# A change to a kernel

A Trainium2 kernel in raw Bass. Each change is traced through the code before it is run; then its result is given, and at the end why.

## The inputs

From the reference program:

~~~python
kernel_name = 'mk_prb_d2_jaxref_r8_2739e7'
~~~

The reference program's inputs, by name, type and shape:

~~~text
L0_attn_hidden_states: float32 [4, 512, 256]
L0_attn_w_qkv: float32 [768, 256]
L0_attn_b_qkv: float32 [768]
L0_attn_w_out: float32 [256, 256]
L0_attn_b_out: float32 [256]
L0_ffn_gate_weight: float32 [16, 256]
L0_ffn_w_gate: float32 [16, 256, 176]
L0_ffn_w_up: float32 [16, 256, 176]
L0_ffn_w_down: float32 [16, 176, 256]
L0_ffn_ws_gate: float32 [256, 352]
L0_ffn_ws_up: float32 [256, 352]
L0_ffn_ws_down: float32 [352, 256]
L1_attn_w_qkv: float32 [384, 256]
L1_attn_b_qkv: float32 [384]
L1_attn_w_out: float32 [256, 256]
L1_attn_b_out: float32 [256]
L1_ffn_W1: float32 [7, 256, 256]
L1_ffn_Wg: float32 [7, 256, 256]
L1_ffn_W2: float32 [7, 256, 256]
L1_ffn_Ws1: float32 [256, 256]
L1_ffn_Wsg: float32 [256, 256]
L1_ffn_Ws2: float32 [256, 256]
L1_ffn_gate_w: float32 [256, 7]
L1_ffn_gate_b: float32 [7]
L1_ffn_biases: float32 [7]
~~~

## The kernel

This version passes the check below. Parts that the changes do not touch are left out, as marked.

~~~python
import concourse.bass as bass
from concourse import mybir
from contextlib import ExitStack
P = 128
B, S, H = 4, 512, 256
T = B * S
TT = T // P
KH = H // P
QT = S // P
E0, TOP0, F0, FS0 = 16, 4, 176, 352
E1, TOP1, F1 = 7, 3, 256
NE, TOP, F = (E0, E1), (TOP0, TOP1), (F0, F1)
# ... lines 13 to 22 left out
NFS0, NFS1 = 3, F1 // P
NG, R, HD = 8, 4, 8
# ... lines 25 to 33 left out
def program(nc, x_in, aw0_in, aw1_in, ws0_in, moe0_in, moe1_in, pad_in, const_in, bias_in, out):
# ... lines 35 to 37 left out
    with ctx:
# ... lines 39 to 63 left out
        xt_hi = [place(f"xt_hi{l}", c, [P, KH, T], f32r) for l, c in enumerate((xt0, xt1))]
        xt_lo = [place(f"xt_lo{l}", c + 4096, [P, KH, T], f32r) for l, c in enumerate((xt0, xt1))]
        xn = [place(f"xn{l}", c, [P, TT, HX]) for l, c in enumerate((xn0, xn1))]
# ... lines 67 to 82 left out
        ws_raw = place("ws_raw", M, [P, NFS0, WD])
        w_shared = [[place(f"wsh0_{f}", work0 + 2 * WD * f, [P, 2, WD], f32r) for f in range(NFS0)],
                    [place(f"wsh1_{f}", c, [P, 2, WD], f32r) for f, c in enumerate((xt1 + 8192, on1 + 4104))]]
# ... lines 86 to 91 left out
        xb = [place(f"xb{l}", a, [P, 2, 2, HX]) for l, (a, c) in enumerate(two)]
        xbh = [place(f"xbh{l}", a + 1032, [P, 2, 2 * KH, P], f32r) for l, (a, c) in enumerate(two)]
        xbl = [place(f"xbl{l}", a + 2056, [P, 2, 2 * KH, P], f32r) for l, (a, c) in enumerate(two)]
        sgb = [place(f"sgb{l}", a, [P, 2, F1]) for l, a in enumerate(hidden)]
        hb = [place(f"hb{l}", a + 512, [P, 2, F1]) for l, a in enumerate(hidden)]
        hbh = [place(f"hbh{l}", c, [P, 2, 2 * KH, P], f32r) for l, (a, c) in enumerate(two)]
        hbl = [place(f"hbl{l}", c + 1024, [P, 2, 2 * KH, P], f32r) for l, (a, c) in enumerate(two)]
        yb = [place(f"yb{l}", c + 2048, [P, 2, 2, H]) for l, (a, c) in enumerate(two)]
        yg = [[place(f"yg{l}_{b}", c, [P, TOP[l], QT, H]) for b, c in enumerate(at)] for l, at in
              enumerate(((xt1, xt1 + 8192, on1, M + 15872), [M + TOP[1] * QT * H * b for b in range(B)]))]
        shared = (work0 + 4608, M + 12288)
        hs_hi = [place(f"hs_hi{l}", c, [P, 4, S], f32r) for l, c in enumerate(shared)]
        hs_lo = [place(f"hs_lo{l}", c + 2048, [P, 4, S], f32r) for l, c in enumerate(shared)]
        sgs = [place(f"sgs{l}", c + 4096, [P, 2, S]) for l, c in enumerate(shared)]
        hhs = [place(f"hhs{l}", c + 5120, [P, 2, S]) for l, c in enumerate(shared)]
        psum = ctx.enter_context(nc.psum_tensor("psum", [P, 8, 512], f32))
        ident = const[:, 0:P]
        low = [const[:, P + 1:P + 1 + E0 * E0], const[:, P + 1 + E0 * E0:CF0 - R]]
        max_rows = const[:, CF0 - R:CF0]
        before, ones = const[:, CF0:CF0 + P], const[:, CF0 + P:CF0 + 2 * P]
# ... lines 112 to 134 left out
        def attention_weights(l, aw, nq, ng):
            take = carve(awr[l])
            a = [take(aw), take(aw)]
            q0, o0 = KH * ng, KH * ng + KH * nq
            return [(w[:, q0:o0].rearrange("p (k n) -> p k n", k=KH),
                     w[:, o0:aw].rearrange("p (k n) -> p k n", k=KH),
                     [w[:, k * ng:k * ng + P] for k in range(KH)]) for w in a], take
        (w0_hi, w0_lo), _ = attention_weights(0, AW0, 3 * H, E0)
# ... lines 143 to 163 left out
        ot = tf(S)
# ... lines 165 to 173 left out
        a_pj, a_hi, a_lo, a_vt, a_vx = sem("a_pj"), sem("a_hi"), sem("a_lo"), sem("a_vt"), sem("a_vx")
# ... lines 175 to 177 left out
        f_gu, f_s, f_h, f_hi, f_lo, f_dn, f_y = (sem(n) for n in ("f_gu", "f_s", "f_h", "f_hi", "f_lo", "f_dn", "f_y"))
# ... lines 179 to 193 left out
        def tiles(l, n):
            return n + l * B * NFS0
# ... lines 196 to 205 left out
        b_pj, b_kv, b_hi, b_lo, b_vt, b_va = (sem(n) for n in ("b_pj", "b_kv", "b_hi", "b_lo", "b_vt", "b_va"))
        b_qd, b_kd, b_sn, b_mx = (sem(n) for n in ("b_qd", "b_kd", "b_sn", "b_mx"))
        b_m1, b_m2, b_mt, b_qm, b_st, b_ex = (sem(n) for n in ("b_m1", "b_m2", "b_mt", "b_qm", "b_st", "b_ex"))
        b_km = sem("b_km")
        b_pv, b_ot, b_ox, b_rc, b_on, b_nt = (sem(n) for n in ("b_pv", "b_ot", "b_ox", "b_rc", "b_on", "b_nt"))
        b_nh, b_nl, b_o, b_y = (sem(n) for n in ("b_nh", "b_nl", "b_o", "b_y"))
        xg = [nc.dram_tensor(f"xg{l}", (ROWS[l], HX), f32, kind="Internal").ap() for l in range(2)]
        yk = [nc.dram_tensor(f"yk{l}", (TOP[l] * T + PAD, H), f32, kind="Internal").ap() for l in range(2)]
        block = ctx.enter_context(nc.Block())
        SPLIT_A0, SPLIT_A1 = 1, 3
        BY_DVE = (5, 6, 7, 8, 10, 12, 14, 15)
        def low_ready(engine, e):
            if e in BY_DVE:
                engine.wait_ge(w_dve, BY_DVE.index(e) + 1)
            else:
                engine.wait_ge(w_pool, sum(n not in BY_DVE for n in range(e + 1)))
        def chunk(n):
            if n < E1 * KH:
                w = wexp[1][:, n * 2 * WD:(n + 1) * 2 * WD]
                return w[:, 0:WD], w[:, WD:2 * WD]
            return w_shared[1][n - E1 * KH][:, 0, :], w_shared[1][n - E1 * KH][:, 1, :]
        def expert0(e):
# ... lines 228 to 233 stand in the diff
            never = QT * R
            if s == NG + 1:
                return {"maxima": 1, "project": never, "values": 4, "outputs": 14}
            if following and NG - 3 <= s < NG:
                return {"maxima": 1, "project": 13, "values": never, "outputs": 11}
            return {"maxima": 1, "project": never, "values": never, "outputs": 14}
        @block.sync
        def _(sp):
            for b in range(B):
                sp.dma_start(x[:, b * QT:(b + 1) * QT, :],
                             x_in[b * S:(b + 1) * S, :].rearrange("(p t) h -> p t h", t=QT)).then_inc(s_x[b], 16)
            sp.dma_start(const[:], const_in).then_inc(s_c, 16)
            sp.dma_start(bias[:], bias_in).then_inc(s_c, 16)
            sp.dma_start(raw0[:], aw0_in).then_inc(s_raw, 16)
            sp.dma_start(ws_raw[:], ws0_in.rearrange("(f p) c -> p f c", p=P)).then_inc(m_ws, 16)
            sp.wait_ge(s_split, SPLIT_A0)
            for l in range(2):
                n = ROWS[l] // PAD
                sp.dma_start(xg[l].rearrange("(n p) h -> n p h", p=PAD),
                             pad_in[l * PAD:(l + 1) * PAD, :].unsqueeze(0).broadcast_to([n, PAD, HX])).then_inc(m_init, 16)
            def load_expert(e):
                if e >= 3:
                    low_ready(sp, e - 3)
                sp.dma_start(stage0[:, e % 3, :], moe0_in[e * P:(e + 1) * P, :]).then_inc(w_raw[e % 3], 16)
            def load_pair(l, j):
                if j >= 2:
                    sp.wait_ge(m_tx, pairs(l, j - 1))
                    sp.wait_ge(m_ix, pairs(l, j - 1))
                sp.dma_start(xb[l][:, j % 2], xg[l][j * 2 * P:(j + 1) * 2 * P, :].rearrange("(n p) h -> p n h", p=P)
                             ).then_inc(m_xb[j % 2], 16)
            def load_results(l, b, k):
                r = k * T + b * S
                sp.dma_start(yg[l][b][:, k], yk[l][r:r + S, :].rearrange("(p t) h -> p t h", t=QT)).then_inc(m_yg[b], 16)
            for e in range(8):
                load_expert(e)
            sp.wait_ge(m_scat, scattered(0, 16 * TT * TOP0))
            load_pair(0, 0)
# ... lines 271 to 277 stand in the diff
                    load_expert(e)
                if j == 12:
                    low_ready(sp, 13)
                    low_ready(sp, E0 - 1)
                    sp.dma_start(raw1[0][:], aw1_in[:, 0:AWA]).then_inc(s_raw, 16)
                    sp.dma_start(raw1[1][:], aw1_in[:, AWA:AW1]).then_inc(s_raw, 16)
            sp.wait_ge(s_split, SPLIT_A1)
            for i in range(2):
                sp.wait_ge(m_st[i], pairs_by_two(0, 32, NPAIR[0] // 2))
            for b in range(B):
                load_results(0, b, 0)
                load_results(0, b, 1)
            def stack_keys(u):
                b, g = u // NG, u % NG
                if g == 0:
                    sp.wait_ge(b_lo, 3 * b + (2 if b else 1))
                if u:
                    sp.wait_ge(b_kd, u * R * 16)
                if u < 4:
                    sp.wait_ge(b_km, u + 3)
                else:
                    sp.wait_ge(b_st, 2 * QT * (u - 3))
                for r in range(R):
# ... lines 301 to 346 left out
        def _(pool):
# ... lines 348 to 379 left out
                pool.wait_ge(m_y, pairs(l, j + 1))
                for i in range(2):
                    nc.gpsimd.indirect_dma_start(yk[l], bass.IndirectOffsetOnAxis(ap=dest[:, j % 8, i:i + 1], axis=0),
                                                 yb[l][:, j % 2, i, :], None).then_inc(m_st[j % 2], 16)
            def low_expert(e):
                w, r = expert0(e), stage0[:, e % 3, :]
                pool.wait_ge(w_hi, e + 1)
                down = slice(WR0 - H, WR0)
                nc.gpsimd.tensor_tensor(w[:, down], r[:, down], w[:, down].bitcast(f32), ALU.subtract)
                nc.gpsimd.tensor_tensor(w[:, WR0:WE0], r[:, 0:WE0 - WR0], w[:, 0:WE0 - WR0].bitcast(f32),
                                        ALU.subtract).then_inc(w_pool, 1)
            def add_results(b):
                pool.wait_ge(m_yg[b], 16 * (TOP0 + TOP1))
                nc.gpsimd.tensor_tensor(yg[1][b][:, 1], yg[1][b][:, 1], yg[1][b][:, 2], ALU.add).then_inc(m_ps, 1)
            for f in range(NFS0):
                pool.wait_ge(m_wsh, f + 1)
                nc.gpsimd.tensor_tensor(w_shared[0][f][:, 1, :], ws_raw[:, f, :], w_shared[0][f][:, 0, :].bitcast(f32),
                                        ALU.subtract).then_inc(m_wsl, 1)
            pool.wait_ge(s_c, 32)
            early = {0: 0, 20: 1, 24: 2, 44: 3, 48: 4}
            for n in range(TT * TOP0):
                if n in early:
# ... lines 402 to 409 stand in the diff
                    low_expert(e)
                if j == 2:
                    pool.wait_ge(a_y, B + 1)
                if 2 <= j < 2 + TT:
                    add_bias(0, j - 2)
                if j == 18:
                    for i, c in enumerate((slice(0, AWA), slice(AWA, AW1))):
                        pool.wait_ge(s_wh, 2 + i)
                        nc.gpsimd.tensor_tensor(awr[1][:, AW1 + c.start:AW1 + c.stop], raw1[i][:],
                                                awr[1][:, c].bitcast(f32), ALU.subtract).then_inc(s_split, 1)
            for b in range(B):
                root(1, b)
            for b in range(B):
                for g in range(NG):
                    pool.wait_ge(b_mt, b * NG + g + 1)
                    u = b * NG + g - 12
                    if 0 <= u < TT:
                        for i in range(TOP1):
                            dispatch(1, u * TOP1 + i)
            for j in range(NPAIR[1]):
                results(1, j)
                if j == 2:
# ... lines 432 to 437 left out
        def _(pe):
            def mm3(o, w_hi, w_lo, x_hi, x_lo, first, last):
                nc.tensor.matmul(o, w_hi, x_hi, start=first, stop=False)
                nc.tensor.matmul(o, w_hi, x_lo, start=False, stop=False)
                return nc.tensor.matmul(o, w_lo, x_hi, start=False, stop=last)
            def tokens_t(layer, b):
                pe.wait_ge(s_xn, layer * TT + (b + 1) * QT)
                for k in range(KH):
                    for t in range(QT):
                        ins = nc.tensor.transpose(psum[:, xt_bank(layer, b, k), t * P:(t + 1) * P],
                                                  xn[layer][:, b * QT + t, k * P:(k + 1) * P], ident)
                    ins.then_inc(s_xnT, 1)
            def logits(layer, b, o):
                gate_hi, gate_lo = (w0_hi[2], w0_lo[2]) if layer == 0 else (w1_hi[2], w1_lo[2])
                tok = slice(b * S, (b + 1) * S)
                for k in range(KH):
                    ins = mm3(o, gate_hi[k], gate_lo[k], xt_hi[layer][:, k, tok], xt_lo[layer][:, k, tok], k == 0, k == KH - 1)
                ins.then_inc(s_lg, 1)
            def logits_by_token(layer):
                pe.wait_ge(s_lt, (layer + 1) * B)
                for b in range(B):
                    for t in range(QT):
                        ins = nc.tensor.transpose(psum[:, 4 + b, t * P:(t + 1) * P], lt[layer][:, b, t * P:(t + 1) * P],
                                                  ident)
                ins.then_inc(s_lx, 1)
            def to_tokens(bank, y_hi, y_lo, w_hi, w_lo, first, last):
                for t in range(QT):
                    tok = slice(t * P, (t + 1) * P)
                    ins = mm3(psum[:, bank + t // 2, (t % 2) * H:(t % 2 + 1) * H], y_hi[:, tok], y_lo[:, tok],
                              w_hi, w_lo, first and t % 2 == 0, last and t % 2 == 1)
# ... lines 468 to 473 left out
            def shared_up(l, j, nf):
                k, f = j // nf, j % nf
                if j >= 2:
                    pe.wait_ge(f_h, tiles(l, j - 1))
                tok = slice(k * S, (k + 1) * S)
                for c in range(2):
                    for i in range(KH):
                        col = slice((c * KH + i) * P, (c * KH + i + 1) * P)
                        ins = mm3(psum[:, 2 * c + j % 2, :], w_shared[l][f][:, 0, col], w_shared[l][f][:, 1, col],
                                  xt_hi[l][:, i, tok], xt_lo[l][:, i, tok], i == 0, i == KH - 1)
                ins.then_inc(f_gu, 1)
            def shared_down(l, j, nf):
                k, f = j // nf, j % nf
                pe.wait_ge(f_lo, tiles(l, j + 1))
# ... lines 488 to 491 left out
            def pair_t(l, j):
# ... lines 493 to 495 left out
                for i in range(2):
                    for c in range(KH):
                        ins = nc.tensor.transpose(psum[:, 4, (i * KH + c) * P:(i * KH + c + 1) * P],
                                                  xb[l][:, j % 2, i, c * P:(c + 1) * P], ident)
# ... lines 500 to 514 left out
            def hidden_t(l, j):
# ... lines 516 to 518 left out
                for i in range(2):
                    for c in range(KH):
                        ins = nc.tensor.transpose(psum[:, 5, (i * KH + c) * P:(i * KH + c + 1) * P],
                                                  hb[l][:, i, c * P:(c + 1) * P], ident)
# ... lines 523 to 550 left out
                            pe.wait_ge(m_wlo, KH * (e + 1))
            def routed(l, banks_free):
                offs = {}
                for j in range(NPAIR[l] + 2):
                    if j == 0:
                        banks_free(4)
                        pair_t(l, 0)
                    if j + 1 < NPAIR[l]:
                        pair_t(l, j + 1)
                    if j < NPAIR[l]:
                        offs[j] = [pe.value_load(eid[0:1, 2 * j + i:2 * j + i + 1], min_val=0,
                                                 max_val=(NE[l] - 1) * (WE0, WE1)[l]) for i in range(2)]
                        experts_ready(l, j)
                        if j < 2:
                            banks_free(2 * j)
                        pair_up(l, j, offs[j])
                    if 0 <= j - 1 < NPAIR[l]:
                        hidden_t(l, j - 1)
                    if j >= 2:
                        if j == 2:
                            banks_free(6)
                        pair_down(l, j - 2, offs[j - 2])
            pe.wait_ge(s_c, 32)
# ... lines 574 to 582 stand in the diff
                for t in range(QT):
                    for c in range(KH):
                        ins = nc.tensor.transpose(psum[:, 6 + t // 2, (t % 2) * H + c * P:(t % 2) * H + (c + 1) * P],
                                                  vt[:, c, t * P:(t + 1) * P], ident)
                    if t % 2:
                        ins.then_inc(a_vx, 1)
            def attention0(b, last):
                pe.wait_ge(a_lo, b * 4 + 4)
                for t in range(QT):
                    if t == 2:
                        pe.wait_ge(a_y, b + 1)
                    for i in range(KH):
                        q = slice(t * P, (t + 1) * P)
                        ins = mm3(psum[:, t, :], qk_hi[:, i, q], qk_lo[:, i, q], qk_hi[:, 2 + i, :],
                                  qk_lo[:, 2 + i, :], i == 0, i == KH - 1)
                    ins.then_inc(a_sc, 1)
                pe.wait_ge(a_vl, b * 2 + 2)
                if not last:
                    project0(0, 4, b + 1, 4)
                for t in range(QT):
                    pe.wait_ge(a_p, b * QT + (t + 1))
                    if not last:
                        pe.wait_ge(a_lo, b * 4 + (5 + t))
                    for c in range(QT):
                        ins = nc.tensor.transpose(psum[:, 4 + t, c * P:(c + 1) * P], prob[:, t, c * P:(c + 1) * P], ident)
                    ins.then_inc(a_pt, 1)
                if not last:
                    project0(4, 6, b + 1, 2)
                pe.wait_ge(a_pl, b * QT + QT)
                for c in range(KH):
                    for t in range(QT):
                        ins = mm3(psum[:, c, :], v_hi[:, t, c * P:(c + 1) * P], v_lo[:, t, c * P:(c + 1) * P],
                                  p_hi[:, t, :], p_lo[:, t, :], t == 0, t == QT - 1)
                    ins.then_inc(a_cx, 1)
                if not last:
                    pe.wait_ge(a_vt, b * 2 + 4)
                    values_by_key0(b + 1)
                pe.wait_ge(a_cl, b * 2 + 2)
                for i in range(KH):
                    ins = to_tokens(2, c_hi[:, i, :], c_lo[:, i, :], w0_hi[1][:, i, :], w0_lo[1][:, i, :],
                                    i == 0, i == KH - 1)
                ins.then_inc(a_o, 1)
            pe.wait_ge(s_split, SPLIT_A0)
            for b in range(B):
                pe.wait_ge(s_xl, 2 * b + 2)
                logits(0, b, psum[:, 2 * b, :])
            logits_by_token(0)
            pe.wait_ge(m_wsl, NFS0)
            shared_up(0, 0, NFS0)
            shared_up(0, 1, NFS0)
            pe.wait_ge(s_lc, 1)
            for j in range(B * NFS0):
                if j + 2 < B * NFS0:
# ... lines 636 to 644 stand in the diff
            pe.wait_ge(a_vt, 2)
            values_by_key0(0)
            pe.wait_ge(a_lo, 4)
            for b in range(B - 1):
                attention0(b, False)
            attention0(B - 1, True)
            def after_attention0(bank):
                if bank == 2:
                    pe.wait_ge(a_y, B + 1)
            routed(0, after_attention0)
            pe.wait_ge(m_y, pairs(0, NPAIR[0]))
            NP, NQ = NG * QT * R, NG * QT
            def project(n, b1, o):
                for i in range(KH):
                    ins = mm3(o, w1_hi[0][:, i, n * P:(n + 1) * P], w1_lo[0][:, i, n * P:(n + 1) * P],
                              xt_hi[1][:, i, bass.ts(b1, S)], xt_lo[1][:, i, bass.ts(b1, S)], i == 0, i == KH - 1)
                ins.then_inc(b_pj, 1)
            def values_by_key(o):
                for t in range(QT):
                    ins = nc.tensor.transpose(o[:, t * P:(t + 1) * P], kv[:, t * P:(t + 1) * P], ident)
                ins.then_inc(b_vt, 1)
            def scores(b, g, i):
# ... lines 667 to 679 left out
            def values(b, g, t):
                pe.wait_ge(b_ex, b * (2 * NQ) + ((g * QT + t) * 2 + 2))
                if t == 0 and g >= 1:
                    pe.wait_ge(b_ot, b * NG + g)
# ... lines 684 to 689 left out
            def outputs_t(b, g):
                pe.wait_ge(b_ot, b * NG + (g + 1))
                for t in range(QT):
                    ins = nc.tensor.transpose(psum[:, 0, t * P:(t + 1) * P], ot[:, t * P:(t + 1) * P], ident)
                ins.then_inc(b_ox, 1)
            def maxima_t(b, g):
                pe.wait_ge(b_m2, b * NG + (g + 1))
                for t in range(QT):
                    ins = nc.tensor.transpose(psum[:, 0, t * P:(t + 1) * P],
                                              mz[:, t].bitcast(f32), ident)
# ... lines 700 to 702 left out
            def stage(b, s, last, early={}):
                front, back = not (last and s == NG), s >= 1
                following = not last and s >= 1
                turn = turns(s, following)
                for i in range(QT * R):
# ... lines 708 to 715 left out
                    if i == turn["maxima"] and back:
                        if s == 2:
                            pe.wait_ge(b_on, b * NG + 1)
                        if not last and s in (NG - 2, NG - 1, NG):
                            pe.wait_ge(b_lo, b * 3 + (s - (NG - 2) + 4))
                        elif s >= 3:
                            pe.wait_ge(b_on, b * NG + (s - 1))
# ... lines 723 to 726 left out
                        if i in TRANSPOSED:
                            scores_t(b, s - 1, TRANSPOSED.index(i))
                        if i in VALUED:
                            values(b, s - 1, VALUED.index(i))
                    if i == turn["project"]:
                        pe.wait_ge(b_on, b * NG + s)
                        project((0, 2, 1)[s - (NG - 3)], b + 1, psum[:, 0, :])
                    if s == NG + 1 and i == turn["values"]:
                        values_by_key(psum[:, 0, :])
                    if i == turn["outputs"] and s >= 2:
                        if s == NG + 1:
                            pe.wait_ge(b_va, b + 2)
                        if routes(b, s):
                            pe.wait_ge(m_tot, layers(1, 1))
                        outputs_t(b, s - 2)
                    if routes(b, s) and i == 12:
                        prefix(1, 0)
                    if s == 0 and i in early:
                        early[i]()
                if not front:
                    values(b, s - 1, QT - 2)
                    values(b, s - 1, QT - 1)
# ... lines 749 to 757 stand in the diff
                    for k in range(1, TOP0):
                        ins = nc.tensor.matmul(psum[:, bank + c, :], ident, yg[0][b][:, k, 2 * c:2 * c + 2, :],
                                               start=(k == 1), stop=(k == TOP0 - 1))
                ins.then_inc(m_ps, 1)
            sum_results(1, 4)
            tokens_t(1, 0)
            sum_results(2, 6)
            pe.wait_ge(s_split, SPLIT_A1)
            pe.wait_ge(s_xl, 2 * B + 2)
            project(2, 0, psum[:, 0, :])
            project(0, 0, psum[:, 2, :])
            pe.wait_ge(s_ve, B + 2)
            sum_results(3, 4)
            pe.wait_ge(b_hi, 1)
            tokens_t(1, 1)
            def last_projection():
                pe.wait_ge(s_xl, 2 * B + 4)
                project(1, 0, psum[:, 0, :])
                pe.wait_ge(b_kv, 1)
                values_by_key(psum[:, 3, :])
            stage(0, 0, False, {3: last_projection, 7: lambda: tokens_t(1, 2), 11: lambda: tokens_t(1, 3)})
            pe.wait_ge(b_lo, 3)
            pe.wait_ge(s_xl, 2 * B + 8)
            for b in range(B):
                logits(1, b, psum[:, 4 + b, :])
            logits_by_token(1)
            pe.wait_ge(s_lc, 2)
            stage(0, 1, False)
            sequence(0, False)
# ... lines 787 to 800 stand in the diff
                    ins = to_tokens(2 * b, on_hi[:, i, tok], on_lo[:, i, tok], w1_hi[1][:, i, :], w1_lo[1][:, i, :],
                                    i == 0, i == KH - 1)
                ins.then_inc(b_o, 1)
            def after_outputs(bank):
                pe.wait_ge(b_y, bank // 2 + 1)
            routed(1, after_outputs)
            pe.wait_ge(m_wlo, NCH1)
            pe.wait_ge(m_h, pairs(1, NPAIR[1]))
            shared_up(1, 0, NFS1)
            shared_up(1, 1, NFS1)
            pe.wait_ge(m_y, pairs(1, NPAIR[1]))
            for j in range(B * NFS1):
                if j + 2 < B * NFS1:
                    shared_up(1, j + 2, NFS1)
                shared_down(1, j, NFS1)
        @block.scalar
        def _(act):
            def copy(o, i):
                return nc.scalar.copy(o, i)
            def high_parts(layer, b):
                for k in range(KH):
                    act.wait_ge(s_xnT, layer * 2 * B + b * KH + k + 1)
                    copy(xt_hi[layer][:, k, b * S:(b + 1) * S], psum[:, xt_bank(layer, b, k), :]).then_inc(s_xh, 1)
# ... lines 824 to 834 left out
            def shared(l, nf):
                for j in range(B * nf):
                    act.wait_ge(f_gu, tiles(l, j + 1))
                    nc.scalar.activation(sgs[l][:, j % 2, :], psum[:, j % 2, :], ACT.Silu).then_inc(f_s, 1)
                    act.wait_ge(f_h, tiles(l, j + 1))
# ... lines 840 to 864 left out
                    act.wait_ge(m_st[j % 2], pairs_by_two(l, 32, j // 2))
                act.wait_ge(m_ix, pairs(l, j + 1))
                for i in range(2):
                    ins = nc.scalar.activation(yb[l][:, j % 2, i, :], psum[:, 6, i * H:(i + 1) * H], ACT.Identity,
                                               scale=share[:, j % 8, i:i + 1])
                ins.then_inc(m_y, 1)
            def routed(l, weights):
                pair_high(l, 0)
                for j in range(NPAIR[l] + 2):
                    if j + 1 < NPAIR[l]:
                        pair_high(l, j + 1)
                    if j < NPAIR[l]:
                        pair_silu(l, j)
                    if 0 <= j - 1 < NPAIR[l]:
                        hidden_high(l, j - 1)
                    if j >= 2:
                        pair_out(l, j - 2)
                    weights(j)
            for b in range(B):
                normalised(0, b)
                if b >= 1:
                    high_parts(0, b - 1)
                if b == 2:
# ... lines 888 to 895 stand in the diff
                    act.wait_ge(a_pj, b1 * 6 + (n + 1))
                    nc.scalar.activation(vt[:, n - 4, :], psum[:, o0 + n - 4, :], ACT.Identity, bias=bq0[:, n:n + 1]).then_inc(a_vt, 1)
            def values_by_key0(b1):
                for c in range(2):
                    act.wait_ge(a_vx, b1 * 2 + (c + 1))
                    copy(v_hi[:, 2 * c:2 * c + 2, :], psum[:, 6 + c, :].rearrange("p (t h) -> p t h", h=H)).then_inc(a_vh, 1)
            def attention0(b, last):
                for t in range(QT):
                    act.wait_ge(a_n, b * QT + (t + 1))
                    nc.scalar.activation(prob[:, t, :], psum[:, t, :], ACT.Exp, scale=1.0 / 16.0, bias=sm[:, 1, t:t + 1],
                                         accum_out=sm[:, 2, t:t + 1]).then_inc(a_e, 1)
                if not last:
                    projections(b + 1, 4)
                else:
                    high_expert(7)
                for t in range(QT):
                    act.wait_ge(a_pt, b * QT + (t + 1))
                    copy(p_hi[:, :, t * P:(t + 1) * P], psum[:, 4 + t, :].rearrange("p (c q) -> p c q", q=P)).then_inc(a_ph, 1)
                if not last:
                    values_projected(b + 1, 2)
                for c in range(KH):
                    act.wait_ge(a_cx, b * 2 + (c + 1))
                    copy(c_hi[:, c, :], psum[:, c, :]).then_inc(a_ch, 1)
                if not last:
                    values_by_key0(b + 1)
            high_parts(0, B - 1)
            act.wait_ge(m_ws, 16)
            for f in range(NFS0):
                copy(w_shared[0][f][:, 0, :], ws_raw[:, f, :]).then_inc(m_wsh, 1)
            for b in range(B):
                logits(0, b, psum[:, 2 * b, :])
            gating_exp(E0, 1, TT)
            shared(0, NFS0)
            act.wait_ge(s_c, 32)
            projections(0, 0)
            values_projected(0, 4)
            values_by_key0(0)
            act.wait_ge(m_wsl, NFS0)
            high_expert(0)
            for b in range(B - 1):
                attention0(b, False)
                if b < 2:
                    high_expert(2 * b + 1)
                    high_expert(2 * b + 2)
            act.wait_ge(a_pj, 6 * B)
            high_expert(5)
            high_expert(6)
            attention0(B - 1, True)
# ... lines 944 to 950 stand in the diff
                    for i, c in enumerate((slice(0, AWA), slice(AWA, AW1))):
                        copy(awr[1][:, c], raw1[i][:]).then_inc(s_wh, 1)
            routed(0, more_experts)
            act.wait_ge(s_split, SPLIT_A1)
            for i in range(2):
                act.wait_ge(m_st[i], pairs_by_two(0, 32, NPAIR[0] // 2))
            for b in range(B):
                for k in (2, 3):
                    r = k * T + b * S
                    act.dma_start(yg[0][b][:, k], yk[0][r:r + S, :].rearrange("(p t) h -> p t h", t=QT)).then_inc(m_yg[b], 16)
            for n in range(2):
                copy(qs[n], zero[:, 0:1].broadcast_to([P, S])).then_inc(b_km, 1)
            for n in range(4):
                copy(km[n], max_rows.unsqueeze(2).broadcast_to([P, R, S])).then_inc(b_km, 1)
            def compact(n, b1, o, at):
                act.wait_ge(b_pj, b1 * 3 + (at + 1))
                if not (isinstance(b1, int) and b1 == 0):
                    if n < 2:
                        act.wait_ge(b_qd, b1 * (NG * 16) - (1 - n) * (NG // 2) * 16)
                    else:
                        act.wait_ge(b_kd, b1 * (NG * R * 16))
                if n < 2:
# ... lines 973 to 980 left out
            def outputs(b, g):
                act.wait_ge(b_pv, b * (NG * QT) + (g + 1) * QT)
                if g >= 1:
                    act.wait_ge(b_ox, b * NG + g)
                copy(ot[:], psum[:, 7, :]).then_inc(b_ot, 1)
            def stage(b, s, last):
                back, following = s >= 1, not last and s >= 1
# ... lines 988 to 1002 left out
                if last and s == NG:
# ... lines 1004 to 1048 left out
        def _(dve):
# ... lines 1050 to 1055 left out
            def moments(layer, b):
# ... lines 1057 to 1062 left out
                tiles = slice(b * QT, (b + 1) * QT)
                v.tensor_scalar(rs[:, 0, tiles], mv[:, tiles, 1], EPS, None, ALU.add).then_inc(s_ve, 1)
            def root(layer, b):
                tiles = slice(b * QT, (b + 1) * QT)
                ve, r0, t1, rstd = (rs[:, i, tiles] for i in (0, 2, 3, 4))
# ... lines 1068 to 1072 left out
                v.scalar_tensor_tensor(out=rs[:, 7, tiles], in0=mv[:, tiles, 0], scalar=-1.0, in1=rstd,
# ... lines 1074 to 1089 left out
            def add_to_tokens(tiles, bank):
                return v.tensor_tensor(x[:, tiles, :], x[:, tiles, :],
# ... lines 1092 to 1150 left out
            def slot_steps(l):
# ... lines 1152 to 1157 left out
                for n, d in enumerate((1, 2, 4, 8)):
# ... lines 1159 to 1222 left out
            def shared(l, nf, between):
                def add_shared(k):
                    noted()
                    dve.wait_ge(f_dn, tiles(l, (k + 1) * nf))
                    add_to_tokens(slice(k * QT, (k + 1) * QT), 6).then_inc(f_y, 1)
                for j in range(B * nf):
                    dve.wait_ge(f_s, tiles(l, j + 1))
                    v.tensor_tensor(hhs[l][:, j % 2, :], sgs[l][:, j % 2, :], psum[:, 2 + j % 2, :], ALU.mult).then_inc(f_h, 1)
# ... lines 1231 to 1233 left out
                    dve.wait_ge(f_hi, tiles(l, j + 1))
# ... lines 1235 to 1269 left out
                    if j >= 1:
                        hidden_low(l, j - 1)
                    weights(j)
            def combine0(b, bank):
                dve.wait_ge(f_y, batches(0, b + 1))
                dve.wait_ge(s_xb, TT)
                dve.wait_ge(m_yg[b], 16 * TOP0)
                tiles = slice(b * QT, (b + 1) * QT)
                for k in range(1 if b else TOP0):
                    noted()
                    note(v.tensor_tensor(x[:, tiles, :], x[:, tiles, :], yg[0][b][:, k], ALU.add))
                if b:
                    dve.wait_ge(m_ps, sums(0, b))
                    noted()
                    note(add_to_tokens(tiles, bank))
                noted()
            def combine1(b):
                dve.wait_ge(f_y, batches(1, b + 1))
                dve.wait_ge(m_ps, sums(1, b + 1))
                for k in range(2):
                    noted()
                    note(v.tensor_tensor(x[:, b * QT:(b + 1) * QT, :], x[:, b * QT:(b + 1) * QT, :], yg[1][b][:, k], ALU.add))
                    if k == 0:
# ... lines 1293 to 1300 stand in the diff
                dve.wait_ge(s_x[b], 16)
                moments(0, b)
                if b >= 1:
                    root(0, b - 1)
            low_parts(0, 0)
            root(0, B - 1)
            low_parts(0, 1)
            dve.wait_ge(s_wh, 1)
            v.tensor_tensor(awr[0][:, AW0:2 * AW0], raw0[:], awr[0][:, 0:AW0].bitcast(f32),
                            ALU.subtract).then_inc(s_split, 1)
            low_parts(0, 2)
            low_parts(0, B - 1)
            take_logits(0, E0)
            exponents(0)
            to_mask, to_slots = mask_steps(0), slot_steps(0)
            def routing0(j, half):
                if j < 6:
                    for _ in range(4):
                        next(to_mask, None)
                if j == 7 and half == 0:
                    place_totals(0, 4)
                if j >= 7:
                    for _ in range(3):
                        next(to_slots, None)
            shared(0, NFS0, routing0)
# ... lines 1326 to 1330 left out
            def values_by_key0(b1):
                for c in range(2):
                    dve.wait_ge(a_vh, b1 * 2 + (c + 1))
                    v.tensor_tensor(v_lo[:, 2 * c:2 * c + 2, :], psum[:, 6 + c, :].rearrange("p (t h) -> p t h", h=H),
                                    v_hi[:, 2 * c:2 * c + 2, :].bitcast(f32), ALU.subtract).then_inc(a_vl, 1)
            def attention0(b, last):
# ... lines 1337 to 1346 left out
                if not last:
# ... lines 1348 to 1353 left out
                if last:
                    low_expert(5)
                    low_expert(6)
                    low_expert(7)
                for c in range(KH):
                    dve.wait_ge(a_ch, b * 2 + (c + 1))
                    v.tensor_tensor(c_lo[:, c, :], psum[:, c, :], c_hi[:, c, :].bitcast(f32), ALU.subtract).then_inc(a_cl, 1)
                if not last:
                    values_by_key0(b + 1)
                dve.wait_ge(a_o, b + 1)
                add_to_tokens(bass.ts(b, QT), 2).then_inc(a_y, 1)
            v.memset(sm[:, 3, 0:1], 0.0).then_inc(a_y, 1)
            values_by_key0(0)
            def low_expert(e):
                w, r = expert0(e), stage0[:, e % 3, :]
                dve.wait_ge(w_hi, e + 1)
                down = slice(WR0 - H, WR0)
                v.tensor_tensor(w[:, down], r[:, down], w[:, down].bitcast(f32), ALU.subtract)
                v.tensor_tensor(w[:, WR0:WE0], r[:, 0:WE0 - WR0], w[:, 0:WE0 - WR0].bitcast(f32),
                                ALU.subtract).then_inc(w_dve, 1)
            for b in range(B - 1):
                attention0(b, False)
            attention0(B - 1, True)
            dve.wait_ge(m_scat, scattered(0, 16 * TT * TOP0))
# ... lines 1378 to 1384 stand in the diff
            combine0(0, 0)
            moments(1, 0)
            root(1, 0)
            combine0(1, 4)
            low_parts(1, 0)
            moments(1, 1)
            root(1, 1)
            def clear():
                then(v.memset(va[:], 0.0))
                v.memset(va[:, :, :, HD:HD + 1], 1.0)
                then(v.memset(mz[:].bitcast(mybir.dt.uint32), 0))
            NP = NG * QT * R
            def compact(n, b1, o, at):
                dve.wait_ge(b_hi, b1 * 3 + (at + 1))
                if n < 2:
                    v.scalar_tensor_tensor(out=qc[:, n, 2, :], in0=o, scalar=bq1[:, n:n + 1],
                                           in1=qc[:, n, 0, :].bitcast(f32), op0=ALU.add, op1=ALU.subtract).then_inc(b_lo, 1)
                else:
                    v.tensor_tensor(kc[:, 1, :], kv[:], kc[:, 0, :].bitcast(f32), ALU.subtract).then_inc(b_lo, 1)
            def values_by_key(b1, o):
                dve.wait_ge(b_vt, b1 + 1)
                v.tensor_copy(va[:, :, :, 0:HD], o.rearrange("p (t c) -> p t c", c=P)[:, :, 64:128]
# ... lines 1407 to 1413 stand in the diff
                                o[:, :, 0:HD].rearrange("p (t r) d -> p t r d", r=R),
                                rec[:].rearrange("p (t r) -> p t r", r=R).unsqueeze(3).broadcast_to([P, QT, R, HD]),
                                ALU.mult).then_inc(b_on, 1)
            def stage(b, s, last, early={}):
                front, following = not (last and s == NG), not last and s >= 1
                turn = turns(s, following)
                first = isinstance(b, int) and b == 0
                for i in range(QT * R):
                    if i in early:
                        early[i]()
                    if first and 3 <= s < NG:
                        next(to_mask1, None)
                    if routes(b, s) and i == 13:
                        place_totals(1, 0)
                    if first and s > NG:
                        next(to_slots1, None)
                    if i == turn["maxima"] + 1 and s >= 1:
                        dve.wait_ge(b_mt, b * NG + s)
                        v.tensor_tensor(qm[(s - 1) % 2], psum[:, 0, :], qs[(s - 1) % 2].bitcast(f32),
                                        ALU.add).then_inc(b_qm, 1)
                    if front:
                        dve.wait_ge(b_sn, b * NP + (s * QT * R + i + 1))
# ... lines 1436 to 1455 left out
            v.memset(rec[:], 0.0).then_inc(b_on, 1)
# ... lines 1457 to 1581 left out
~~~

## The check

Each version is built for the chip and then run in the instruction-level simulator with its race detector on. The run must end, and the outputs must be finite and agree with the reference within bounds. A version can fail by a data race, a semaphore race, a deadlock, NaN or inf, wrong values, a read of memory that it has not written, or a refusal by the build. The simulator fills memory that was never written with NaN and refuses most reads of bytes that still belong to an earlier tile. The race detector takes semaphore waits and drains, with what follows from them, as order. Queue order serves between TensorE's matmuls and transposes, except in the row-tile case below; on another engine it does not order a compute instruction's write after an earlier compute instruction's read, whatever the distance. It also counts as data races, when nothing orders them, two engines on one PSUM bank and 32-partition quadrant, reads included; two matmuls from different row tiles of one tiling mode into one bank and quadrant; and two Pool instructions in which different Q7 cores both read or both write the same 16 partitions, the cores being counted from each operand's start partition. A wait on an engine's compute instruction covers its earlier compute instructions. Most reads of SBUF or PSUM bytes last written under another tensor's name are refused, padding included.

## Change 1, to the kernel above

~~~diff
--- before.py
+++ after.py
@@ -228,6 +228,7 @@
             return wexp[0][:, e * WE0:(e + 1) * WE0]
         def xt_bank(layer, b, k):
             return ((0, 2), (3, 0), (6, 7), (4, 5))[b][k] if layer == 1 else 2 * b + k
+        PROJECTED = (0, 2, 1, 3, 4, 5)
         def routes(b, s):
             return isinstance(b, int) and b == 0 and s == NG
         def turns(s, following):
@@ -271,7 +272,7 @@
             load_pair(0, 1)
             for e in range(8, 11):
                 load_expert(e)
-            more = {2: (11, 12), 3: (13,), 4: (14,), 5: (15,)}
+            more = {3: (11,), 4: (12,), 5: (13, 14), 6: (15,)}
             for j in range(2, NPAIR[0]):
                 load_pair(0, j)
                 for e in more.get(j, ()):
@@ -402,8 +403,7 @@
                     low_expert(early[n])
                 dispatch(0, n)
             low_expert(9)
-            low_expert(11)
-            more = {0: (13,)}
+            more = {0: (11,), 1: (13,)}
             for j in range(NPAIR[0]):
                 results(0, j)
                 for e in more.get(j, ()):
@@ -574,9 +574,9 @@
             for b in range(B):
                 tokens_t(0, b)
             def project0(n0, n1, b1, o0):
-                for n in range(n0, n1):
+                for n in PROJECTED[n0:n1]:
                     for i in range(KH):
-                        ins = mm3(psum[:, o0 + n - n0, :], w0_hi[0][:, i, n * P:(n + 1) * P], w0_lo[0][:, i, n * P:(n + 1) * P],
+                        ins = mm3(psum[:, o0 + n - (n0 // 4) * 4, :], w0_hi[0][:, i, n * P:(n + 1) * P], w0_lo[0][:, i, n * P:(n + 1) * P],
                                   xt_hi[0][:, i, bass.ts(b1, S)], xt_lo[0][:, i, bass.ts(b1, S)], i == 0, i == KH - 1)
                     ins.then_inc(a_pj, 1)
             def values_by_key0(b1):
@@ -636,9 +636,12 @@
                     shared_up(0, j + 2, NFS0)
                 if j == 6:
                     prefix(0, 4)
+                if j == B * NFS0 - 1:
+                    pe.wait_ge(f_h, tiles(0, B * NFS0 - 1))
+                    project0(0, 2, 0, 0)
+                    pe.wait_ge(f_h, tiles(0, B * NFS0))
+                    project0(2, 4, 0, 0)
                 shared_down(0, j, NFS0)
-            pe.wait_ge(f_h, tiles(0, B * NFS0))
-            project0(0, 4, 0, 0)
             pe.wait_ge(m_tot, layers(0, 1))
             project0(4, 6, 0, 4)
             pe.wait_ge(f_y, batches(0, B))
@@ -749,9 +752,6 @@
             def sequence(b, last):
                 for s in range(2, NG + (1 if last else 2)):
                     stage(b, s, last)
-                if last:
-                    pe.wait_ge(b_on, b * NG + NG)
-                    outputs_t(b, NG - 1)
             def sum_results(b, bank):
                 pe.wait_ge(m_yg[b], 16 * TOP0)
                 for c in range(2):
@@ -787,14 +787,24 @@
             for b in range(1, B - 1):
                 sequence(b, False)
             sequence(B - 1, True)
-            pe.wait_ge(b_on, B * NG + 1)
-            for b in range(B):
+            def attention_t(b):
                 for k in range(KH):
                     for t in range(QT):
                         ins = nc.tensor.transpose(psum[:, 2 * b + k, t * P:(t + 1) * P],
                                                   on[:, b * QT + t, k * P:(k + 1) * P], ident)
                     ins.then_inc(b_nt, 1)
-            for b in range(B):
+            pe.wait_ge(b_on, B * NG)
+            attention_t(0)
+            attention_t(1)
+            pe.wait_ge(b_ot, B * NG)
+            for t in range(QT):
+                ins = nc.tensor.transpose(psum[:, 7, t * P:(t + 1) * P], ot[:, t * P:(t + 1) * P], ident)
+            ins.then_inc(b_ox, 1)
+            attention_t(2)
+            for b in range(B):
+                if b == 1:
+                    pe.wait_ge(b_on, B * NG + 1)
+                    attention_t(B - 1)
                 tok = slice(b * S, (b + 1) * S)
                 pe.wait_ge(b_nl, 2 * b + 2)
                 for i in range(KH):
@@ -888,8 +898,8 @@
                     act.wait_ge(s_raw, 16)
                     copy(awr[0][:, 0:AW0], raw0[:]).then_inc(s_wh, 1)
             def projections(b1, o0):
-                for n in range(4):
-                    act.wait_ge(a_pj, b1 * 6 + (n + 1))
+                for i, n in enumerate(PROJECTED[:4]):
+                    act.wait_ge(a_pj, b1 * 6 + i + 1)
                     nc.scalar.activation(qk_hi[:, n, :], psum[:, o0 + n, :], ACT.Identity, bias=bq0[:, n:n + 1]).then_inc(a_hi, 1)
             def values_projected(b1, o0):
                 for n in (4, 5):
@@ -944,7 +954,7 @@
             act.wait_ge(a_o, B)
             act.wait_ge(m_scat, scattered(0, 16 * TT * TOP0))
             def more_experts(j):
-                for e in {0: (8, 9), 1: (10, 11), 2: (12, 13), 3: (14,), 4: (15,)}.get(j, ()):
+                for e in {1: (8, 9), 2: (10, 11), 3: (12, 13), 4: (14, 15)}.get(j, ()):
                     high_expert(e)
                 if j == 20:
                     act.wait_ge(s_raw, 3 * 16)
@@ -1293,8 +1303,8 @@
                         yield
                 noted()
             def projections(b1, o0):
-                for n in range(4):
-                    dve.wait_ge(a_hi, b1 * 4 + (n + 1))
+                for i, n in enumerate(PROJECTED[:4]):
+                    dve.wait_ge(a_hi, b1 * 4 + i + 1)
                     v.scalar_tensor_tensor(out=qk_lo[:, n, :], in0=psum[:, o0 + n, :], scalar=bq0[:, n:n + 1],
                                            in1=qk_hi[:, n, :].bitcast(f32), op0=ALU.add, op1=ALU.subtract).then_inc(a_lo, 1)
             for b in range(B):
@@ -1378,7 +1388,7 @@
             v.memset(hb[0][:], 0.0).then_inc(m_pad, 1)
             dve.wait_ge(m_pad, 1)
             def more_experts(j):
-                for e in {0: (8,), 1: (10,), 2: (12,), 3: (14,), 4: (15,)}.get(j, ()):
+                for e in {1: (8,), 2: (10,), 3: (12,), 4: (14, 15)}.get(j, ()):
                     low_expert(e)
             routed(0, more_experts)
             dve.wait_ge(a_y, B + 1)
@@ -1407,7 +1417,7 @@
                               .rearrange("p t (g d) -> p t g d", d=HD)).then_inc(b_va, 1)
             def normalise(b, g):
                 dve.wait_ge(b_ox, b * NG + (g + 1))
-                o = psum[:, 0, :].rearrange("p (q c) -> p q c", c=32)
+                o = psum[:, 7 if b * NG + g == B * NG - 1 else 0, :].rearrange("p (q c) -> p q c", c=32)
                 v.reciprocal(rec[:].unsqueeze(2), o[:, :, HD:HD + 1]).then_inc(b_rc, 1)
                 dve.wait_ge(b_rc, b * NG + (g + 1))
                 v.tensor_tensor(on[:, bass.ts(b, QT), g * 32:(g + 1) * 32].rearrange("p t (r d) -> p t r d", d=HD),
~~~

### Trace

1. The hunks in diff order.
 - `PROJECTED = (0, 2, 1, 3, 4, 5)` is a new constant.
 - SP `more`: loads of experts 11 to 15 move to later pairs (stage0 slots e % 3, `w_raw`).
 - Pool: `low_expert(11)` moves behind `results(0, 0)`, 13 behind `results(0, 1)`.
 - PE `project0`: issue order 0, 2, 1, 3, bank `o0 + n - (n0 // 4) * 4`, `a_pj`.
 - PE layer 0 shared loop: projection of batch 0 moves ahead of the last `shared_down`, with `f_h` waits.
 - `sequence`: the tail `outputs_t` and its `b_on` wait go.
 - PE layer 1 end: `attention_t`, last output transposes in bank 7, waits on `b_on` and `b_ot`.
 - ACT `projections`: order PROJECTED, `a_pj`, `a_hi`.
 - ACT and DVE `more_experts`: each a pair later.
 - DVE `projections`: order PROJECTED, `a_hi`, `a_lo`.
 - DVE `normalise`: bank 7 for the very last group.

2. Bank formula. `project0(0, 2, 0, 0)` takes n = 0, 2 into banks 0, 2. `project0(2, 4, 0, 0)` takes n = 1, 3; 2 // 4 is 0, so banks 1, 3. `project0(4, 6, b + 1, 2)` takes n = 4, 5 into banks 2, 3. `project0(0, 4, b + 1, 4)` gives bank 4 + n. The ACT read `psum[:, o0 + n, :]` names the same banks, so placement agrees everywhere.

3. Are banks 0 and 2 free at j = 11 in the shared loop? `shared_up` uses banks `j % 2` and `2 + j % 2`: j = 10 holds 0 and 2, j = 11 holds 1 and 3. `f_h` reaches 11 when DVE has multiplied j = 10 out of bank 2, after `f_s` 11, which ACT raised on its read of bank 0. So the first wait frees 0 and 2. `f_h` 12 frees 1 and 3 likewise. Up j = 11 was issued at trip j = 9, and the last deferred instruction is `shared_down(11)` alone. Does anything before `f_h` 12 need it? The printed multiply waits only on `f_s`; nearby DVE lines are left out, and `add_shared(3)` needs all twelve downs, whose products come first. No cycle shows.

4. Counts in the new order. The i-th ACT projection waits `a_pj` b1 * 6 + i + 1, matching the i-th PE projection; the i-th DVE one waits `a_hi` b1 * 4 + i + 1, matching the i-th ACT one. `values_projected` still waits for n + 1 = 5 and 6, unchanged positions. The producer-to-consumer direction holds.

5. The release direction: who uses these counts to reuse a bank? `attention0` on PE, for not last:
 `pe.wait_ge(a_lo, b * 4 + (5 + t))`, then `nc.tensor.transpose(psum[:, 4 + t, ...], prob[...])`.
 With b = 0 the waits are 5, 6, 7, 8 for banks 4, 5, 6, 7. Batch 1's increments of `a_lo` now come as 5 for n = 0 (bank 4), 6 for n = 2 (bank 6), 7 for n = 1 (bank 5), 8 for n = 3 (bank 7).
 - t = 0: bank 4, value 5 covers it.
 - t = 1: bank 5, value 6 covers banks 4 and 6 only. Bank 5 still holds projection n = 1, to be read by ACT into `qk_hi[:, 1, :]` and by DVE into `qk_lo[:, 1, :]`.
 - t = 2: bank 6, value 7 covers banks 4, 6, 5.
 - t = 3: value 8 covers all.
 In the old order value 6 was exactly bank 5's DVE read. The wait was not altered with the order.

6. Does another wait close t = 1? The other one there is `pe.wait_ge(a_p, b * QT + (t + 1))`. ACT runs four Exps, then `projections(b + 1, 4)`; an Exp's completion orders nothing about ACT's later reads of bank 5. The incrementer of `a_p` is in the left-out lines of DVE's `attention0`. If DVE ran all its projections ahead of the second `a_p`, that wait would cover bank 5; but the printed `a_lo` wait per t would then serve nothing, and the probabilities need only `a_e`, which ACT raises before its projections. The ten left-out lines before DVE's `if not last:` leave room for maxima and normalisation, with the batch-dependent projections under the `if`. On that reading `a_p` orders nothing here.
 `a_pj` says only that PE produced the bank. DVE's second low read waited on ACT's second projection (n = 2), so ACT's read of bank 5, the third, is also behind nothing PE has observed.

7. Consequence. PE's four transposes into bank 5 may run while ACT or DVE reads bank 5 on all quadrants. PSUM does not arbitrate: the Trainium skill (PSUM) says TensorE writing a bank and quadrant that ScalarE or VectorE reads at once raises a collision and the reader mostly gets wrong data. Even without simultaneity, projection n = 1 could be overwritten before being read. This recurs for b = 0, 1, 2.

8. Experts. ACT's j = 2 needs 11, which SP loads after pair 3 and `low_ready(8)`, met by DVE at j = 1. Pair 3 needs `m_tx` 2, from PE's j = 0. Expert 14 waits low 11, which Pool does after `results(0, 0)`; that needs `m_y` 1, raised in ACT's j = 2 ahead of its experts. Expert 15 waits low 12, from DVE's j = 3. No cycle appears; `experts_ready` is left out.

9. Layer 1 tail. `b_on` starts with the memset's 1, so B * NG = 32 means `normalise(3, 6)` is done and bank 0 is free; batches 0 and 1 of `on` are complete. `b_ot` 32 is ACT's last copy out of bank 7, so transposes into 7 follow it. `normalise(3, 7)` has index 31 and reads 7. `attention_t(3)`, banks 6 and 7, waits 33, that read's successor. `attention_t(2)` uses 4 and 5; the last `values` waited on `b_ex`, though the lines assigning score banks are left out. `to_tokens(0)` before `attention_t(3)` waits `b_nl` 2, which needs batch 0's transposes and a `b_ox` already issued. The tail holds on printed lines.

10. Weighing. The reordered projections leave bank 5 guarded by the count that now belongs to bank 6, and both of bank 5's readers lie on other engines. The remaining doubt is the hidden place of `a_p`. The forecast is an unordered PE write against ACT and DVE reads of PSUM bank 5 in the first `attention0`, reported as a data race.

Verdict before the run: it fails with a data race (chance of passing: 7 in 100).

### Result

The version failed with a data race.

~~~text
PsumBankConflict: PSUM bank conflict (core 0): PE WRITE(psum) and the earlier Activation READ(psum) both use PSUM bank 5, partitions 0-31, and nothing orders them: the earlier instruction is Activation instruction #74 and engine PE is only synchronized with Activation instructions through #73.
Prior Instruction I-15891 : ACT Activation wait:S[a_pj]>=9 out=[dt.float32r@work_r0_144_set+512:[[12288, 128], [1, 512]]] in=[dt.float32@psum_set+2560:[[4096, 128], [1, 512]], dt.float32@bias_51_set+1:[[535, 128], [1, 1]], 1, 0] func=ActivationFunctionType.Identity  update:S[a_hi]++1
Current Instruction I-2303 :  PE Matmult wait:S[a_lo]>=6 out=[dt.float32@psum_set+2560:[[4096, 128], [1, 128]]] in=[dt.float32@const_50_set:[[827, 128], [1, 128]], dt.float32@work_f0_145_set+1536:[[3088, 128], [1, 128]]] start_tensor_calc=True stop_tensor_calc=True is_transpose=True tile_size=(128, 128) tile_position=(0, 0) 
~~~

## Trying a fix

Step 5 of the trace found this fault. ACT instruction #74 waits `a_pj` 9, which is 1 * 6 + 2 + 1: the third projection, n = 1, in bank 5. PE's transpose waits `a_lo` 6, reaching only #73. Bank 4 + t needs 5 plus t's position in `PROJECTED`.

~~~diff
--- before.py
+++ after.py
@@ -603,5 +603,5 @@
                     pe.wait_ge(a_p, b * QT + (t + 1))
                     if not last:
-                        pe.wait_ge(a_lo, b * 4 + (5 + t))
+                        pe.wait_ge(a_lo, b * 4 + 5 + PROJECTED.index(t))
                     for c in range(QT):
                         ins = nc.tensor.transpose(psum[:, 4 + t, c * P:(c + 1) * P], prob[:, t, c * P:(c + 1) * P], ident)
~~~

The waits become 5, 7, 6, 8 for banks 4, 5, 6, 7, so each names DVE's read of its own bank, and that read follows ACT's through `a_hi`. The other printed `a_lo` waits ask for whole batches. PE issues all four projections before these waits, so a cycle is unlikely. The doubt lies in later parts this stop hid: the moved experts with the left-out `experts_ready`, and the layer 1 tail. Chance of passing: 82 in 100.

The patched version passed the check.

The run confirms that the waits 5, 7, 6, 8 end the conflict over bank 5 and form no deadlock; the patched version was not run on a chip. The patch cures the fault and keeps every hunk. Bank 5's transposes now stand behind the reads of bank 6 too, so the wait for 6 at t = 2 adds nothing. The moved experts and the layer 1 tail passed only as part of the whole.

## Why change 1 failed

The rule that decides the case is in the code: a bank may be rewritten only behind its last reader, and here a running count stands for a particular bank. In the passing kernel the natural order protected bank 5, because the sixth `a_lo` was the low read of projection n = 1.

A chip could be harmed too, where the two accesses meet in time: the Trainium skill on PSUM says that such a collision raises an error and mostly gives the reader wrong data (not run).

The trace in hindsight. Steps 5 and 6 decided it, and both hold. Recounted, one line is false, without bearing on the verdict: step 1 says of ACT's and DVE's `more_experts` that each is a pair later, but expert 15 stays at j = 4 on both engines; the others in those tables move. Step 6 rested on left-out DVE lines for `a_p`; the result settles that doubt, since PE was synchronized with ACT only through the second projection. That DVE's read of bank 5 was unordered as well follows from the count, 7 against 6, but the message names only ACT's. The left-out lines behind steps 8 and 9 stay unprinted; the patched version keeps those hunks and passed.

To carry over. When the order of work feeding a counting semaphore is permuted, recount every wait on it, above all those by which another engine reuses a bank or buffer, and not only the producer-to-consumer waits that the edit touched.
